# A change to a kernel

A Trainium2 kernel in raw Bass. Each change is traced through the code before it is run; then its result is given, and at the end why.

## The inputs

The reference program's inputs, by name, type and shape:

~~~text
x: float32 [4, 256, 256]
fside_BxSxS_0: float32 [4, 256, 256]
cond_512: float32 [4, 64]
L0_cond_w: float32 [256]
L0_cond_u: float32 [256]
L0_ffn_w_router: float32 [256]
L0_ffn_wq: float32 [256, 2048]
L0_ffn_bq: float32 [2048]
L0_ffn_wk: float32 [256, 1024]
L0_ffn_bk: float32 [1024]
L0_ffn_wv: float32 [256, 1024]
L0_ffn_bv: float32 [1024]
L0_ffn_wo: float32 [2048, 256]
L0_ffn_w_gate: float32 [256, 1024]
L0_ffn_w_up: float32 [256, 1024]
L0_ffn_w_down: float32 [1024, 256]
L0_ffn_ln1_w: float32 [256]
L0_ffn_ln2_w: float32 [256]
L1_cond_w: float32 [256]
L1_cond_u: float32 [256]
L1_ffn_gate_w: float32 [256, 64]
L1_ffn_bias: float32 [64]
L1_ffn_w_gate: float32 [64, 256, 96]
L1_ffn_w_up: float32 [64, 256, 96]
L1_ffn_w_down: float32 [64, 96, 256]
L1_ffn_ws_gate: float32 [256, 96]
L1_ffn_ws_up: float32 [256, 96]
L1_ffn_ws_down: float32 [96, 256]
L2_cond_w: float32 [256]
L2_cond_u: float32 [256]
L2_ffn_gate_w: float32 [8, 256]
L2_ffn_w_up: float32 [704, 256]
L2_ffn_w_gate: float32 [704, 256]
L2_ffn_w_down: float32 [256, 704]
L2_ffn_up_A: float32 [8, 16, 256]
L2_ffn_up_B: float32 [8, 704, 16]
L2_ffn_gate_A: float32 [8, 16, 256]
L2_ffn_gate_B: float32 [8, 704, 16]
L2_ffn_down_A: float32 [8, 16, 704]
L2_ffn_down_B: float32 [8, 256, 16]
L3_cond_w: float32 [256]
L3_cond_u: float32 [256]
L3_ffn_w_gating: float32 [2, 256, 1024]
L3_ffn_w_linear: float32 [1024, 256]
~~~

## The kernel

This version passes the check below. Parts that the changes do not touch are left out, as marked.

~~~python
from contextlib import ExitStack
import numpy as np
import concourse.bass as bass
import concourse.mybir as mybir
F32, BF16, U32, I32, I16 = (mybir.dt.float32, mybir.dt.bfloat16, mybir.dt.uint32, mybir.dt.int32, mybir.dt.int16)
ALU = mybir.AluOpType
ACT = mybir.ActivationFunctionType
AX = mybir.AxisListType
P = 128
B, T, C = 4, 256, 256
N = B * T
CT = C // P
NT = N // P
TD = 64
LAYERS = 4
CHUNK = 512
NCH = N // CHUNK
TOP = T // 8
HD, NH, NKV = 128, 16, 8
QK = NH + NKV
F0 = 1024
F0T = F0 // P
PICKED = -3e38
NOWHERE = 3e38
E1, K1, F1, G1, KG1 = 64, 6, 96, 8, 4
CAP = 2 * (2 * 128 * K1 // E1)
SLOTS = E1 * CAP
ST = SLOTS // P
GE = 8
NG = E1 // GE
GS = GE * CAP
GT = GS // P
ROW = C + E1
XRING = 12
LOW = -1e30
E2, R2, H2 = 8, 16, 704
H2T = (H2 + P - 1) // P
H2W = [min(P, H2 - i * P) for i in range(H2T)]
F3 = 1024
F3T = F3 // P
# ... lines 41 to 43 left out
K_ID, K_IOTA, K_DESC = 0, P, P + N
K_CAUS = K_DESC + N
K_TAB = K_CAUS + P
TABW = 192
K_JM = K_TAB + 2 * TABW
K_BB = K_JM + TOP
K_EM = K_BB + 1
K_W = K_EM + ST * E1
V_W, V_U, V_WR, V_LN1, V_LN2 = 0, 8, 16, 18, 20
V_TINY, V_CAP = 22, 23
V_N = 24
EUK_MAX = float(np.exp(np.float32(30.0)))
DEN_MIN = 1e-8
def build(nc, I, out):
    ctx = ExitStack()
    with ctx:
        def sb(name, shape, dt=F32):
            return ctx.enter_context(nc.sbuf_tensor(name, shape, dt))
        sems = {}
        def S(name):
            if name not in sems:
                sems[name] = ctx.enter_context(nc.semaphore(name))
            return sems[name]
        xT, kT, ekT, ekvT, cT = (sb(n, [P, CT, N]) for n in ("xT", "kT", "ekT", "ekvT", "cT"))
        ratio = [sb(f"ratio{i}", [P, CT, N]) for i in range(2)]
# ... lines 69 to 72 left out
        vecs = sb("vecs", [P, V_N])
        tsum, tf, dsc, nosc = (sb(n, [P, B]) for n in ("tsum", "tf", "dsc", "nosc"))
        dw = sb("dw", [P, 2 * LAYERS])
        dec = sb("dec", [P, 2 * LAYERS, B])
        AC = 25780
        arena = sb("arena", [P, AC])
        bank = [ctx.enter_context(nc.psum_tensor(f"bank{i}", [P, CHUNK], F32)) for i in range(8)]
        scratch = nc.dram_tensor("token_rows", [N + 1, ROW], F32, kind="Internal").ap()
        slotd = nc.dram_tensor("slot_tokens", [E1, CAP], F32, kind="Internal").ap()
        ident = const[:, K_ID:K_ID + P]
        iota = const[:, K_IOTA:K_IOTA + N]
# ... lines 84 to 86 left out
        jmask = const[:, K_JM:K_JM + TOP]
        bbase = const[:, K_BB:K_BB + 1]
        emask = const[:, K_EM:K_EM + ST * E1].rearrange("p (t e) -> p t e", e=E1)
        def at(off, *dims, rows=P):
            n = int(np.prod(dims))
            assert off + n <= AC, (off, dims)
            v = arena[0:rows, off:off + n]
            if len(dims) == 2:
                v = v.rearrange("p (a b) -> p a b", b=dims[1])
            if len(dims) == 3:
                v = v.rearrange("p (a b c) -> p a b c", b=dims[1], c=dims[2])
            return v
# ... lines 99 to 106 left out
        su0 = at(o, F0T, P); hm0 = at(o + 1024, F0T, P); o += 3072
        rot_a, rot_b = at(o, CHUNK), at(o + 512, CHUNK); o += 1024
        spread4 = at(o - 1024, P, rows=B)
        vtok = at(o, NKV, HD); o += 1024
        qkT = at(o, QK, P); oT0 = at(o, NH, P); o += 3072
        bias8 = at(o, 512, rows=8); o += 512
        xs, xn, ao, x1, dl, sq = (at(o + i * C, C) for i in range(6)); o += 6 * C
        hT0 = h2T0 = at(o, CT, P); o += CT * P
        cs = at(o, TABW); o += TABW
        wbat = at(o, CT, B * B); o += CT * B * B
        scr = at(o, T, rows=B); top4 = at(o + 256, TOP, rows=B); m8a = at(o + 288, 8, rows=B)
        vsel = at(o + 296, TOP); o += 352
# ... lines 119 to 121 left out
        GW = GE * (2 * CT * F1 + C)
# ... lines 123 to 125 left out
        xg = at(o, XRING, ROW)
        sc1, sb1, tm1, mk1, w1 = (at(o + i * 512, NT, E1) for i in range(5))
        hi4, lo4 = at(o + 2560, 64, 4), at(o + 2816, 64, 4)
        hi2, mi2, lo2 = (at(o + 3072 + 128 * i, 64, 2) for i in range(3)); o += XRING * ROW
        xgT = [at(o + 768 * i, CT, GS) for i in range(2)]; ctok1 = at(o, NT, C); o += 1536
        outT1 = at(o, CT, GS); o += 768
        st1 = [at(o + GT * N // 2 * i, GT * N // 2).bitcast(BF16).rearrange("p (t n) -> p t n", n=N) for i in range(2)]
        o += GT * N
        PW = 3 * GT * C // 2
        part1 = [at(o, PW).bitcast(BF16).rearrange("p (s t c) -> p s t c", s=3, t=GT)]; val1 = at(o, N, rows=E1); o += 1536
        sg1, h1 = at(o, GS, rows=F1), at(o + GS, GS, rows=F1); zrow = at(o, ROW, rows=1); o += 2 * GS
        shg, shh = at(o, N, rows=F1), at(o + N, N, rows=F1); wsel = at(o, ST // 2, E1)
        part1.append(at(o + ST // 2 * E1, PW).bitcast(BF16).rearrange("p (s t c) -> p s t c", s=3, t=GT)); o += 2 * N
        gw1 = at(o, CT, E1); o += CT * E1
        wsg, wsu = at(o, CT, F1), at(o + CT * F1, CT, F1); o += 2 * CT * F1
        wsd = at(o, C, rows=F1); o += C
        bias1 = at(o, E1); o += E1
        outw = at(o, GT, C)
        gs1, m8b = at(o, NT, G1), at(o + 64, NT, 8); o += 256
        gmk, gpn = at(o + 256, 64), at(o + 320, 64); o += 384
        m8c = at(o, NT, 8); o += 192
# ... lines 147 to 149 left out
        tokf, toki, wslot = at(o, ST), at(o + ST, ST), at(o + 2 * ST, ST); o += 3 * ST
# ... lines 151 to 155 left out
        wdn2, adn, bdn = at(5120, H2T, C), at(6656, H2T, P), at(7424, C)
        wg3 = at(7680, CT * F3).bitcast(BF16).rearrange("p (a b) -> p a b", a=CT)
        o = 10240
        zu, zg = at(o, N), at(o + N, N); lbuf = [at(o + 512 * i, 512) for i in range(8)]; o += 4096
        mt2, cw2 = at(o - 2048, N, rows=2 + 2 * E2), at(o - 1024, N, rows=2)
        spread2 = at(o + 2 * N, 2, P, rows=2 + 2 * E2)
        m1b, m2b, c1b, c2b = (at(o + N * i, N) for i in range(4)); o += 4 * N
        zu1, zud, zg1, zgd = (at(o + N * i, N) for i in range(4)); o += 4 * N
        lg2, v82, i82, i82f = (at(o + 64 * i, NT, E2) for i in range(4)); o += 256
        oh2 = at(o, NT, 2 + 2 * E2); o += NT * (2 + 2 * E2)
        s2 = at(o, 16, rows=2); gw2 = at(o + 16, CT, E2); o += 32
        wl3 = at(o, F3T * C // 2).bitcast(BF16).rearrange("p (a b) -> p a b", b=C); o += F3T * C // 2
        assert o <= AC, o
        c8 = wA[:, 0, :].bitcast(BF16).rearrange("p (a b) -> p a b", a=CT)
        mg3, tmp3 = wB, wD
        low3 = wA[:, 1, :].bitcast(BF16).rearrange("p (a b) -> p a b", a=CT)
        nan3 = ekvT[:, 1, 0:CHUNK].bitcast(BF16).rearrange("p (a b) -> p a b", a=CT)
        def pair3(t, ct, off):
            return t[:, ct, off:off + CHUNK].bitcast(BF16).rearrange("p (a b) -> p a b", a=2)
# ... lines 175 to 182 left out
        def l2bufs(it):
            return lbuf[0], lbuf[1], lbuf[3 + (it % 2)], lbuf[2], lbuf[5 + (it % 2)], lbuf[7]
# ... lines 185 to 207 left out
            def experts(g):
                if g >= 2:
                    sp.wait_ge(S("ffn1_done"), g - 1)
                r = ring[g % 2]
                e = slice(g * GE, (g + 1) * GE)
                sp.dma_start(r["g"], I["w_gate1"][:, e, :]).then_inc(S(f"ring{g % 2}_in"), 16)
                sp.dma_start(r["u"], I["w_up1"][:, e, :]).then_inc(S(f"ring{g % 2}_in"), 16)
                sp.dma_start(r["d"], I["w_down1"][:, e, :]).then_inc(S(f"ring{g % 2}_in"), 16)
# ... lines 216 to 251 left out
        def _(pool):
            steps = [0]
            def step(ins):
                steps[0] += 1
                ins.then_inc(S("pool_step"), 1)
                pool.wait_ge(S("pool_step"), steps[0])
# ... lines 258 to 268 left out
            for t in range(ST):
                if t >= XRING:
                    pool.wait_ge(S("xgT_done"), (t - XRING) // GT + 1)
                    pool.wait_ge(S("wslot_ready"), 1)
                g.indirect_dma_start(xg[:, t % XRING, :], None, scratch[:, :],
                                     bass.IndirectOffsetOnAxis(ap=toki[:, t:t + 1].bitcast(U32), axis=0)
                                     ).then_inc(S(f"gather{t // GT % 4}"), 16)
# ... lines 276 to 292 left out
        def _(act):
            steps = [0]
            def step(ins):
                steps[0] += 1
                ins.then_inc(S("act_step"), 1)
                act.wait_ge(S("act_step"), steps[0])
            s = nc.scalar
            def euk(l):
                for ct in range(CT):
                    u = vecs[:, V_U + 2 * l + ct:V_U + 2 * l + ct + 1]
                    if l == 0:
                        s.activation(ratio[1][:, ct, :], kT[:, ct, :], ACT.Exp, bias=u).then_inc(S("euk_ready"), 1)
                    else:
                        act.wait_ge(S("den_summed"), CT * (l - 1) + ct + 1)
                        s.activation(wD[:, ct, :], kT[:, ct, :], ACT.Exp, bias=u).then_inc(S("euk_ready"), 1)
            def guess_log(l):
                act.wait_ge(S("den_ready"), l)
                s.activation(ratio[l % 2][:], wC[:], ACT.Ln, bias=vecs[:, V_TINY:V_TINY + 1]).then_inc(S("guess_step"), 1)
            def guess_cut(l):
                act.wait_ge(S("guess_step"), 2 * l + 1)
                s.activation(ratio[l % 2][:], ratio[l % 2][:], ACT.Relu, bias=vecs[:, V_CAP:V_CAP + 1]).then_inc(S("guess_step"), 1)
            def guess_exp(l):
                act.wait_ge(S("guess_step"), 2 * l + 2)
                s.activation(ratio[l % 2][:], ratio[l % 2][:], ACT.Exp, bias=vecs[:, V_CAP:V_CAP + 1],
                             scale=-1.0).then_inc(S("guess_ready"), 1)
            def gate(l):
                for ct in range(CT):
                    if l == 0:
                        act.wait_ge(S("x_in"), 16)
                    else:
                        act.wait_ge(S(f"x{l}_ready"), 2 * ct + 2)
                    s.activation(cT[:, ct, :], xT[:, ct, :], ACT.Sigmoid).then_inc(S("sig_ready"), 1)
            def gate3(ch):
                cc = slice(ch * CHUNK, (ch + 1) * CHUNK)
                act.wait_ge(S("x3_ready"), 2 * ch + 2)
                s.activation(cT[:, :, cc], xT[:, :, cc], ACT.Sigmoid).then_inc(S("sig3_ready"), 1)
# ... lines 329 to 338 left out
            for j in range(4):
                ct, ch = divmod(j, NCH)
                act.wait_ge(S("den0_done"), j + 1)
                last = s.activation(ratio[0][:, ct, ch * CHUNK:(ch + 1) * CHUNK], bank[j][:], ACT.Ln, bias=vecs[:, V_TINY:V_TINY + 1])
            last.then_inc(S("guess_step"), 1)
            guess_cut(0)
            guess_exp(0)
            for j in range(4):
                act.wait_ge(S("ctr0_done"), j + 1)
# ... lines 348 to 354 left out
            act.wait_ge(S("score0_ready"), 1)
            s.activation(col0[:, 8:9], col0[:, 2:3], ACT.Sigmoid).then_inc(S("gate0_ready"), 1)
            guess_log(1)
            guess_cut(1)
            guess_exp(1)
            for j in range(2):
                act.wait_ge(S("qkv_done"), 7 + j)
# ... lines 362 to 390 left out
                s.copy(shh[:, j * CHUNK:(j + 1) * CHUNK], bank[j][0:F1, :]).then_inc(S("shu_read"), 1)
            euk(2)
            guess_log(2)
            guess_cut(2)
            guess_exp(2)
            for g in range(NG):
                for ct in range(CT):
                    act.wait_ge(S("xgT_done"), g + 1)
                    if g >= 2:
                        act.wait_ge(S("gu1_done"), g - 1)
                    s.copy(xgT[g % 2][:, ct, :], bank[6 + ct][:, 0:GS]).then_inc(S("xgT_ready"), 1)
                if g == 4:
                    euk(3)
                if g == 6:
                    guess_log(3)
                if g == 7:
                    guess_cut(3)
                    guess_exp(3)
                act.wait_ge(S("gu1_done"), g + 1)
                if g >= 1:
                    act.wait_ge(S("h1_ready"), g)
                s.activation(sg1, bank[4][0:F1, 0:GS], ACT.Silu).then_inc(S("sg1_ready"), 1)
                for ct in range(CT):
                    act.wait_ge(S("ffn1_done"), g + 1)
                    if g >= 1:
                        act.wait_ge(S("outtr_done"), g)
                    s.copy(outT1[:, ct, :], bank[6 + ct][:, 0:GS]).then_inc(S("outT_ready"), 1)
            gate(2)
            for i in range(4):
                z, j = divmod(i, 2)
                act.wait_ge(S("z2_done"), i + 1)
# ... lines 422 to 460 left out
        def _(dve):
            steps = [0]
            def step(ins):
                steps[0] += 1
                ins.then_inc(S("dve_step"), 1)
                dve.wait_ge(S("dve_step"), steps[0])
            v = nc.vector
            def back(buf, ct, b, lo, hi):
                return buf[:, ct, b * T + lo:b * T + hi][:, ::-1]
            def both_ways(l, ct, b, fwd, bwd, x):
                d = dec[:, 2 * l + ct, b:b + 1].to_broadcast([P, T])
                v.tensor_tensor_scan(fwd[:, ct, b * T:(b + 1) * T], d, x[:, ct, b * T:(b + 1) * T], 0.0, ALU.mult, ALU.add)
                return v.tensor_tensor_scan(back(bwd, ct, b, 0, T - 1), back(x, ct, b, 1, T), d[:, 0:T - 1], 0.0, ALU.add, ALU.mult)
            def last_tokens(bwd):
                v.memset(bwd[:].rearrange("p c (b t) -> p c b t", b=B)[:, :, :, T - 1], 0.0)
            def den_scans(l, ct, b):
                both_ways(l, ct, b, wC, wD, ekT).then_inc(S("den_scans"), 1)
            def num_scans(l, ct, b):
                both_ways(l, ct, b, wA, wB, ekvT).then_inc(S("num_scans"), 1)
            def den_sum(l, ct):
                dve.wait_ge(S("den_scans"), 8 * l + 4 * ct + 4)
                v.tensor_tensor(wC[:, ct, :], wC[:, ct, :], wD[:, ct, :], ALU.add).then_inc(S("den_summed"), 1)
            def den(l, ct):
                dve.wait_ge(S("euk_ready"), CT * l + ct + 1)
                dve.wait_ge(S("den_summed"), CT * (l - 1) + ct + 1)
                last = v.scalar_tensor_tensor(wC[:, ct, :], wD[:, ct, :], EUK_MAX, wC[:, ct, :], ALU.min, ALU.add)
                if ct == CT - 1:
                    last.then_inc(S("den_ready"), 1)
            def num_sum(l, ct):
                dve.wait_ge(S("num_scans"), 8 * l + 4 * ct + 4)
                v.tensor_tensor(wA[:, ct, :], wA[:, ct, :], wB[:, ct, :], ALU.add).then_inc(S("quot_terms"), 1)
            def num_own(l, ct):
                v.scalar_tensor_tensor(wD[:, ct, :], wD[:, ct, :], EUK_MAX, kT[:, ct, :], ALU.min, ALU.mult).then_inc(S("num_own"), 1)
            def num(l, ct):
                dve.wait_ge(S("num_own"), CT * l + ct + 1)
                dve.wait_ge(S("quot_terms"), 3 * CT * (l - 1) + ct + 1)
                v.tensor_tensor(wA[:, ct, :], wA[:, ct, :], wD[:, ct, :], ALU.add).then_inc(S("quot_terms"), 1)
            def newton(l, ct):
                y, t = ratio[l % 2][:, ct, :], wC[:, ct, :]
                dve.wait_ge(S("guess_ready"), l + 1)
                step(v.scalar_tensor_tensor(t, t, DEN_MIN, y, ALU.max, ALU.mult))
                v.scalar_tensor_tensor(t, t, -2.0, y, ALU.add, ALU.mult).then_inc(S("quot_terms"), 1)
            def quotient(l):
                dve.wait_ge(S("quot_terms"), 3 * CT * l)
                for b in range(B):
                    last = v.scalar_tensor_tensor(ratio[l % 2][:, :, b * T:(b + 1) * T], wA[:, :, b * T:(b + 1) * T],
                                                  nosc[:, b:b + 1], wC[:, :, b * T:(b + 1) * T], ALU.mult, ALU.mult)
                last.then_inc(S("ratio_ready"), 1)
            def cond(l):
                dve.wait_ge(S("ratio_ready"), l)
                for ct in range(CT):
                    dve.wait_ge(S("sig_ready"), 2 * l + ct + 1)
                    v.tensor_tensor(cT[:, ct, :], cT[:, ct, :], ratio[l % 2][:, ct, :], ALU.mult).then_inc(S("c_ready"), 1)
# ... lines 514 to 589 left out
            def sumsq(x, c):
                step(v.tensor_tensor(sq, x, x, ALU.mult))
                step(v.reduce_sum(col0[:, c:c + 1], sq, AX.X))
                v.tensor_scalar(col0[:, c:c + 1], col0[:, c:c + 1], 1.0 / C, 1e-6, ALU.mult, ALU.add).then_inc(S("ssq0"), 1)
# ... lines 594 to 737 left out
            dve.wait_ge(S("slotT_done"), 1)
            step(v.tensor_scalar(tokf, bank[4][:, 0:ST], -1.0, float(N), ALU.mult, ALU.add))
            v.tensor_copy(toki.bitcast(U32), tokf).then_inc(S("toki_ready"), 1)
            def slot_weights(h):
                for t in range(4):
                    dve.wait_ge(S(f"gather{t}"), 16 * GT * (h + 1))
                if h == 0:
                    dve.wait_ge(S("shdown_done"), 1)
                step(v.tensor_tensor(wsel, xg[:, :, C:ROW], emask[:, h * XRING:(h + 1) * XRING, :], ALU.mult))
                v.reduce_sum(wslot[:, h * XRING:(h + 1) * XRING], wsel, AX.X).then_inc(S("wslot_ready"), 1)
                dve.wait_ge(S("wslot_ready"), h + 1)
            dve.wait_ge(S("gather0"), 16 * GT)
            for ct in range(CT):
                for b in range(B):
                    num_scans(2, ct, b)
            slot_weights(0)
            for g in range(NG):
                if g == 4:
                    slot_weights(1)
                dve.wait_ge(S("sg1_ready"), g + 1)
                if g >= 1:
                    dve.wait_ge(S("ffn1_done"), g)
                v.tensor_tensor(h1, sg1, bank[5][0:F1, 0:GS], ALU.mult).then_inc(S("h1_ready"), 1)
                if g >= 2:
                    dve.wait_ge(S("scat1_done"), (g - 1) * GT)
                for t in range(GT):
                    i = g * GT + t
                    v.tensor_scalar(st1[g % 2][:, t, :], iota, tokf[:, i:i + 1], None, ALU.is_equal).then_inc(S("st1_ready"), 1)
                if g == 0:
                    num_sum(2, 0)
                    num_sum(2, 1)
                    num_own(2, 0)
                if g == 1:
                    newton(2, 0)
                    newton(2, 1)
                if g == 2:
                    dve.wait_ge(S("ratio_ready"), 2)
                    last_tokens(wD)
                    den_scans(3, 0, 0)
                    den_scans(3, 0, 1)
                    den_scans(3, 0, 2)
                if g == 3:
                    den_scans(3, 1, 2)
                    den_scans(3, 1, 3)
                    den_sum(3, 0)
                if g == 4:
                    num_scans(3, 0, 2)
                    num_scans(3, 0, 3)
                    num_scans(3, 1, 0)
                if g == 5:
                    den(3, 0)
                    den(3, 1)
                if g == 6:
                    num_own(3, 0)
                    num_own(3, 1)
                dve.wait_ge(S("outtr_done"), g + 1)
                for t0, t1_, bk in ((0, 2, 4), (2, 3, 5)):
                    n = t1_ - t0
                    i = g * GT + t0
                    v.tensor_tensor(outw[:, t0:t1_, :], bank[bk][:, 0:n * C].rearrange("p (a c) -> p a c", a=n),
                                    wslot[:, i:i + n].unsqueeze(2).to_broadcast([P, n, C]), ALU.mult).then_inc(S("out1_ready"), 1)
                dve.wait_ge(S("out1_ready"), 2 * g + 2)
                for s_ in range(2):
                    step(v.tensor_copy(part1[g % 2][:, s_, :, :], outw))
                    step(v.tensor_tensor(outw, outw, part1[g % 2][:, s_, :, :], ALU.subtract))
                v.tensor_copy(part1[g % 2][:, 2, :, :], outw).then_inc(S("part1_ready"), 1)
                dve.wait_ge(S("part1_ready"), g + 1)
                if g == 0:
                    num_own(2, 1)
                    num(2, 0)
                    num(2, 1)
                if g == 1:
                    quotient(2)
                if g == 2:
                    den_scans(3, 0, 3)
                    den_scans(3, 1, 0)
                    den_scans(3, 1, 1)
                if g == 3:
                    den_sum(3, 1)
                    num_scans(3, 0, 0)
                    num_scans(3, 0, 1)
                if g == 4:
                    num_scans(3, 1, 1)
                    num_scans(3, 1, 2)
                    num_scans(3, 1, 3)
                if g == 5:
                    num_sum(3, 0)
                    num_sum(3, 1)
                if g == 6:
                    num(3, 0)
                    num(3, 1)
            newton(3, 0)
            newton(3, 1)
            quotient(3)
            for i in range(4):
                ct, ch = divmod(i, 2)
                if i == 0:
                    dve.wait_ge(S("scat1_done"), ST)
                xx = xT[:, ct, ch * CHUNK:(ch + 1) * CHUNK]
                v.tensor_tensor(xx, xx, bank[i][:], ALU.add).then_inc(S("x2_ready"), 1)
            cond(2)
            dve.wait_ge(S("logit2_done"), 1)
            step(v.tensor_copy(lg2, bank[4][:, 0:NT * E2].rearrange("p (t e) -> p t e", e=E2)))
            for t in range(NT):
# ... lines 842 to 860 left out
            def masks(k):
                for j in range(2):
                    dve.wait_ge(S("mb2_done"), 2 * k + j + 1)
                    v.tensor_scalar((m1b, m2b)[k][:, j * CHUNK:(j + 1) * CHUNK], bank[4 + 2 * k + j][:], 2.0, None,
                                    ALU.mult).then_inc(S("mb2_ready"), 1)
                dve.wait_ge(S("mb2_ready"), 2 * k + 2)
# ... lines 867 to 938 left out
            def out3(ch):
                for ct in range(CT):
                    dve.wait_ge(S("y3_ready"), 2 * ch + ct + 1)
                    if ch:
                        dve.wait_ge(S(f"stored{ct}"), 16)
                    v.tensor_tensor(r3[ct], xT[:, ct, ch * CHUNK:(ch + 1) * CHUNK], y3[ct], ALU.add).then_inc(S("out_ready"), 1)
# ... lines 945 to 965 left out
        def _(pe):
            mm, tr = nc.tensor.matmul, nc.tensor.transpose
            def tokens_to_rows(banks, layer):
                for i in range(NT):
                    bk = bank[banks[i // 2]]
                    for ct in range(CT):
                        o_ = (i % 2) * C + ct * P
                        last = tr(bk[:, o_:o_ + P], cT[:, ct, i * P:(i + 1) * P], ident)
                    if i % 2:
                        last.then_inc(S(f"ctr{layer}_done"), 1)
# ... lines 976 to 1014 left out
            def rows_to_channels(n):
                pe.wait_ge(S("xn_ready"), n + 1)
                for ct in range(CT):
                    last = tr(bank[6][:, ct * P:(ct + 1) * P], xn[:, ct * P:(ct + 1) * P], ident)
                last.then_inc(S("xnT_done"), 1)
# ... lines 1020 to 1112 left out
            def rows_in(g):
                pe.wait_ge(S(f"gather{g % 4}"), 16 * GT * (g // 4 + 1))
                if g == 0:
                    pe.wait_ge(S("v48_ready"), 1)
                else:
                    pe.wait_ge(S("outT_ready"), 2 * g)
                for t in range(GT):
                    i = g * GT + t
                    for ct in range(CT):
                        last = tr(bank[6 + ct][:, t * P:(t + 1) * P], xg[:, i % XRING, ct * P:(ct + 1) * P], ident)
                last.then_inc(S("xgT_done"), 1)
            def gate_up(g):
                r = ring[g % 2]
                pe.wait_ge(S(f"ring{g % 2}_in"), 48 * (g // 2 + 1))
                pe.wait_ge(S("xgT_ready"), 2 * g + 2)
                if g == 0:
                    pe.wait_ge(S("toki_ready"), 1)
                    pe.wait_ge(S("shg_ready"), 2)
                else:
                    pe.wait_ge(S("out1_ready"), 2 * g)
                for bk, w in ((4, r["g"]), (5, r["u"])):
                    for e in range(GE):
                        for ct in range(CT):
                            last = mm(bank[bk][0:F1, e * CAP:(e + 1) * CAP], w[:, e, ct * F1:(ct + 1) * F1],
                                      xgT[g % 2][:, ct, e * CAP:(e + 1) * CAP], start=(ct == 0), stop=(ct == CT - 1))
                last.then_inc(S("gu1_done"), 1)
            def down(g):
                r = ring[g % 2]
                pe.wait_ge(S("h1_ready"), g + 1)
                for e in range(GE):
                    for ct in range(CT):
                        last = mm(bank[6 + ct][:, e * CAP:(e + 1) * CAP], r["d"][:, e, ct * P:(ct + 1) * P],
                                  h1[:, e * CAP:(e + 1) * CAP], start=True, stop=True)
                last.then_inc(S("ffn1_done"), 1)
            def rows_out(g):
                pe.wait_ge(S("outT_ready"), 2 * g + 2)
                for t in range(GT):
                    for ct in range(CT):
                        last = tr(bank[4 + t // 2][:, (t % 2) * C + ct * P:(t % 2) * C + (ct + 1) * P],
                                  outT1[:, ct, t * P:(t + 1) * P], ident)
                last.then_inc(S("outtr_done"), 1)
            def scatter(g, t):
                i = g * GT + t
                pe.wait_ge(S("st1_ready"), i + 1)
                pe.wait_ge(S("part1_ready"), g + 1)
                for ct in range(CT):
                    for s_ in range(3):
                        for ch in range(NCH):
                            last = mm(bank[2 * ct + ch][:], part1[g % 2][:, s_, t, ct * P:(ct + 1) * P],
                                      st1[g % 2][:, t, ch * CHUNK:(ch + 1) * CHUNK], start=False, stop=(i == ST - 1 and s_ == 2))
                last.then_inc(S("scat1_done"), 1)
            rows_in(0)
            for g in range(NG):
                gate_up(g)
                if g:
                    scatter(g - 1, 0)
                    scatter(g - 1, 1)
                down(g)
                if g:
                    scatter(g - 1, 2)
                rows_out(g)
                if g < NG - 1:
                    rows_in(g + 1)
            for t in range(GT):
                scatter(NG - 1, t)
            pe.wait_ge(S("c_ready"), 4)
            pe.wait_ge(S("gw2_in"), 16)
            for i in range(NT):
                for ct in range(CT):
                    last = mm(bank[4][:, i * E2:(i + 1) * E2], cT[:, ct, i * P:(i + 1) * P], gw2[:, ct, :],
                              start=(ct == 0), stop=(ct == CT - 1))
            last.then_inc(S("logit2_done"), 1)
# ... lines 1185 to 1203 left out
            def weights_to_rows():
                pe.wait_ge(S("cw2_ready"), 1)
                for i in range(4):
                    k, j = divmod(i, 2)
                    pe.wait_ge(S("mb2_ready"), i + 1)
                    mm(bank[4 + i][:], ident[0:2, k:k + 1].to_broadcast([2, P]), cw2[:, j * CHUNK:(j + 1) * CHUNK],
                       start=True, stop=True).then_inc(S("cb2_done"), 1)
# ... lines 1211 to 1247 left out
            NI = NCH * H2T
# ... lines 1249 to 1265 left out
            def gu3(it):
                ch, f = divmod(it, F3T)
                cc = slice(ch * CHUNK, (ch + 1) * CHUNK)
                pe.wait_ge(S("c8_ready"), ch + 1)
                if it >= 2:
                    pe.wait_ge(S("u3_ready"), it - 1)
                for bk, o_ in ((bank[2 * (it % 2)], 0), (bank[2 * (it % 2) + 1], F3)):
                    for ct in range(CT):
                        last = mm(bk[:], wg3[:, ct, o_ + f * P:o_ + (f + 1) * P], c8[:, ct, cc], start=(ct == 0), stop=(ct == CT - 1))
                last.then_inc(S("gu3_done"), 1)
            def down3(pair):
                ch, p = divmod(pair, F3T // 2)
                pe.wait_ge(S("q3_ready"), pair + 1)
                for h in range(2):
                    f = 2 * p + h
                    for ct in range(CT):
                        last = mm(bank[4 + 2 * ch + ct][:], wl3[:, f, ct * P:(ct + 1) * P], q3[pair % 2][:, h, :],
                                  start=(f == 0), stop=(f == F3T - 1))
                last.then_inc(S("down3_done"), 1)
# ... lines 1285 to 1308 left out
def kernel(**inp):
# ... lines 1310 to 1312 left out
    def halves(w):
        return np.ascontiguousarray(w.reshape(-1, P, w.shape[1]).transpose(1, 0, 2))
    def cols(v):
        return v.reshape(CT, P).T
# ... lines 1317 to 1348 left out
    for name, x in arr.items():
        maps["in_" + name] = np.ascontiguousarray(x)
        aps[name] = nc.dram_tensor("in_" + name, list(x.shape), mybir.dt.from_np(x.dtype), kind="ExternalInput").ap()
    out = nc.dram_tensor("out_x", [P, CT, N], F32, kind="ExternalOutput").ap()
# ... lines 1353 to 1357 left out
~~~

## The check

Each version is built for the chip and then run in the instruction-level simulator with its race detector on. The run must end, and the outputs must be finite and agree with the reference within bounds. A version can fail by a data race, a semaphore race, a deadlock, NaN or inf, wrong values, a read of memory that it has not written, or a refusal by the build. The simulator fills memory that was never written with NaN and refuses most reads of bytes that still belong to an earlier tile.

## Change 1, to the kernel above

~~~diff
--- before.py
+++ after.py
@@ -3,6 +3,7 @@
 import concourse.bass as bass
 import concourse.mybir as mybir
 F32, BF16, U32, I32, I16 = (mybir.dt.float32, mybir.dt.bfloat16, mybir.dt.uint32, mybir.dt.int32, mybir.dt.int16)
+F32R = mybir.dt.float32r
 ALU = mybir.AluOpType
 ACT = mybir.ActivationFunctionType
 AX = mybir.AxisListType
@@ -32,6 +33,7 @@
 GT = GS // P
 ROW = C + E1
 XRING = 12
+RRING = 4
 LOW = -1e30
 E2, R2, H2 = 8, 16, 704
 H2T = (H2 + P - 1) // P
@@ -74,8 +76,13 @@
         tsum, tf, dsc, nosc = (sb(n, [P, B]) for n in ("tsum", "tf", "dsc", "nosc"))
         dw = sb("dw", [P, 2 * LAYERS])
         dec = sb("dec", [P, 2 * LAYERS, B])
-        AC = 25780
+        AC, A2 = 20660, 5120
         arena = sb("arena", [P, AC])
+        early = nc.sbuf_tensor("early", [P, A2], F32)
+        arena2 = early.__enter__()
+        early.__exit__(None, None, None)
+        onehot1 = sb("onehot1", [P, GT, N], F32R)
+        rows1 = sb("rows1", [P, RRING, 2, C], F32R)
         bank = [ctx.enter_context(nc.psum_tensor(f"bank{i}", [P, CHUNK], F32)) for i in range(8)]
         scratch = nc.dram_tensor("token_rows", [N + 1, ROW], F32, kind="Internal").ap()
         slotd = nc.dram_tensor("slot_tokens", [E1, CAP], F32, kind="Internal").ap()
@@ -87,10 +94,11 @@
         jmask = const[:, K_JM:K_JM + TOP]
         bbase = const[:, K_BB:K_BB + 1]
         emask = const[:, K_EM:K_EM + ST * E1].rearrange("p (t e) -> p t e", e=E1)
-        def at(off, *dims, rows=P):
+        def at(off, *dims, rows=P, buf=None):
+            buf = arena if buf is None else buf
             n = int(np.prod(dims))
-            assert off + n <= AC, (off, dims)
-            v = arena[0:rows, off:off + n]
+            assert off + n <= (AC if buf is arena else A2), (off, dims)
+            v = buf[0:rows, off:off + n]
             if len(dims) == 2:
                 v = v.rearrange("p (a b) -> p a b", b=dims[1])
             if len(dims) == 3:
@@ -107,12 +115,12 @@
         su0 = at(o, F0T, P); hm0 = at(o + 1024, F0T, P); o += 3072
         rot_a, rot_b = at(o, CHUNK), at(o + 512, CHUNK); o += 1024
         spread4 = at(o - 1024, P, rows=B)
-        vtok = at(o, NKV, HD); o += 1024
-        qkT = at(o, QK, P); oT0 = at(o, NH, P); o += 3072
-        bias8 = at(o, 512, rows=8); o += 512
+        vtok = at(0, NKV, HD, buf=arena2)
+        qkT = at(1024, QK, P, buf=arena2); oT0 = at(1024, NH, P, buf=arena2)
+        bias8 = at(4096, 512, rows=8, buf=arena2)
+        cs = at(4608, TABW, buf=arena2)
         xs, xn, ao, x1, dl, sq = (at(o + i * C, C) for i in range(6)); o += 6 * C
         hT0 = h2T0 = at(o, CT, P); o += CT * P
-        cs = at(o, TABW); o += TABW
         wbat = at(o, CT, B * B); o += CT * B * B
         scr = at(o, T, rows=B); top4 = at(o + 256, TOP, rows=B); m8a = at(o + 288, 8, rows=B)
         vsel = at(o + 296, TOP); o += 352
@@ -126,21 +134,16 @@
         xg = at(o, XRING, ROW)
         sc1, sb1, tm1, mk1, w1 = (at(o + i * 512, NT, E1) for i in range(5))
         hi4, lo4 = at(o + 2560, 64, 4), at(o + 2816, 64, 4)
-        hi2, mi2, lo2 = (at(o + 3072 + 128 * i, 64, 2) for i in range(3)); o += XRING * ROW
+        hi2, mi2, lo2 = (at(o + 3072 + 128 * i, 64, 2) for i in range(3)); zrow = at(o + 3456, ROW, rows=1); o += XRING * ROW
         xgT = [at(o + 768 * i, CT, GS) for i in range(2)]; ctok1 = at(o, NT, C); o += 1536
         outT1 = at(o, CT, GS); o += 768
-        st1 = [at(o + GT * N // 2 * i, GT * N // 2).bitcast(BF16).rearrange("p (t n) -> p t n", n=N) for i in range(2)]
-        o += GT * N
-        PW = 3 * GT * C // 2
-        part1 = [at(o, PW).bitcast(BF16).rearrange("p (s t c) -> p s t c", s=3, t=GT)]; val1 = at(o, N, rows=E1); o += 1536
-        sg1, h1 = at(o, GS, rows=F1), at(o + GS, GS, rows=F1); zrow = at(o, ROW, rows=1); o += 2 * GS
-        shg, shh = at(o, N, rows=F1), at(o + N, N, rows=F1); wsel = at(o, ST // 2, E1)
-        part1.append(at(o + ST // 2 * E1, PW).bitcast(BF16).rearrange("p (s t c) -> p s t c", s=3, t=GT)); o += 2 * N
+        shg, shh = at(o, N, rows=F1), at(o + N, N, rows=F1)
+        val1 = at(o, N, rows=E1); wsel = at(o + N, GT, E1); o += 2 * N
+        sg1, h1 = at(o, GS, rows=F1), at(o + GS, GS, rows=F1)
         gw1 = at(o, CT, E1); o += CT * E1
         wsg, wsu = at(o, CT, F1), at(o + CT * F1, CT, F1); o += 2 * CT * F1
         wsd = at(o, C, rows=F1); o += C
         bias1 = at(o, E1); o += E1
-        outw = at(o, GT, C)
         gs1, m8b = at(o, NT, G1), at(o + 64, NT, 8); o += 256
         gmk, gpn = at(o + 256, 64), at(o + 320, 64); o += 384
         m8c = at(o, NT, 8); o += 192
@@ -156,15 +159,16 @@
         wdn2, adn, bdn = at(5120, H2T, C), at(6656, H2T, P), at(7424, C)
         wg3 = at(7680, CT * F3).bitcast(BF16).rearrange("p (a b) -> p a b", a=CT)
         o = 10240
-        zu, zg = at(o, N), at(o + N, N); lbuf = [at(o + 512 * i, 512) for i in range(8)]; o += 4096
-        mt2, cw2 = at(o - 2048, N, rows=2 + 2 * E2), at(o - 1024, N, rows=2)
+        zu, zg = at(o, N), at(o + N, N); o += 2 * N
+        lbuf = [at(512 * i, 512, buf=arena2) for i in range(8)]
+        mt2, cw2 = at(2048, N, rows=2 + 2 * E2, buf=arena2), at(3072, N, rows=2, buf=arena2)
         spread2 = at(o + 2 * N, 2, P, rows=2 + 2 * E2)
         m1b, m2b, c1b, c2b = (at(o + N * i, N) for i in range(4)); o += 4 * N
         zu1, zud, zg1, zgd = (at(o + N * i, N) for i in range(4)); o += 4 * N
-        lg2, v82, i82, i82f = (at(o + 64 * i, NT, E2) for i in range(4)); o += 256
+        lg2, v82, i82, i82f = (at(4736 + 64 * i, NT, E2) for i in range(4))
         oh2 = at(o, NT, 2 + 2 * E2); o += NT * (2 + 2 * E2)
         s2 = at(o, 16, rows=2); gw2 = at(o + 16, CT, E2); o += 32
-        wl3 = at(o, F3T * C // 2).bitcast(BF16).rearrange("p (a b) -> p a b", b=C); o += F3T * C // 2
+        wl3 = at(4096, F3T * C // 2, buf=arena2).bitcast(BF16).rearrange("p (a b) -> p a b", b=C)
         assert o <= AC, o
         c8 = wA[:, 0, :].bitcast(BF16).rearrange("p (a b) -> p a b", a=CT)
         mg3, tmp3 = wB, wD
@@ -269,7 +273,7 @@
             for t in range(ST):
                 if t >= XRING:
                     pool.wait_ge(S("xgT_done"), (t - XRING) // GT + 1)
-                    pool.wait_ge(S("wslot_ready"), 1)
+                    pool.wait_ge(S("wslot_ready"), (t - XRING) // GT + 1)
                 g.indirect_dma_start(xg[:, t % XRING, :], None, scratch[:, :],
                                      bass.IndirectOffsetOnAxis(ap=toki[:, t:t + 1].bitcast(U32), axis=0)
                                      ).then_inc(S(f"gather{t // GT % 4}"), 16)
@@ -308,11 +312,12 @@
             def guess_log(l):
                 act.wait_ge(S("den_ready"), l)
                 s.activation(ratio[l % 2][:], wC[:], ACT.Ln, bias=vecs[:, V_TINY:V_TINY + 1]).then_inc(S("guess_step"), 1)
-            def guess_cut(l):
-                act.wait_ge(S("guess_step"), 2 * l + 1)
-                s.activation(ratio[l % 2][:], ratio[l % 2][:], ACT.Relu, bias=vecs[:, V_CAP:V_CAP + 1]).then_inc(S("guess_step"), 1)
+            def guess_cut(l, ct):
+                act.wait_ge(S("guess_step"), 3 * l + 1)
+                s.activation(ratio[l % 2][:, ct, :], ratio[l % 2][:, ct, :], ACT.Relu,
+                             bias=vecs[:, V_CAP:V_CAP + 1]).then_inc(S("guess_step"), 1)
             def guess_exp(l):
-                act.wait_ge(S("guess_step"), 2 * l + 2)
+                act.wait_ge(S("guess_step"), 3 * l + 3)
                 s.activation(ratio[l % 2][:], ratio[l % 2][:], ACT.Exp, bias=vecs[:, V_CAP:V_CAP + 1],
                              scale=-1.0).then_inc(S("guess_ready"), 1)
             def gate(l):
@@ -322,6 +327,12 @@
                     else:
                         act.wait_ge(S(f"x{l}_ready"), 2 * ct + 2)
                     s.activation(cT[:, ct, :], xT[:, ct, :], ACT.Sigmoid).then_inc(S("sig_ready"), 1)
+            def gate2():
+                for i in range(4):
+                    ct, ch = divmod(i, 2)
+                    cc = slice(ch * CHUNK, (ch + 1) * CHUNK)
+                    act.wait_ge(S("x2_ready"), i + 1)
+                    s.activation(cT[:, ct, cc], xT[:, ct, cc], ACT.Sigmoid).then_inc(S("sig_ready"), 1)
             def gate3(ch):
                 cc = slice(ch * CHUNK, (ch + 1) * CHUNK)
                 act.wait_ge(S("x3_ready"), 2 * ch + 2)
@@ -341,7 +352,8 @@
                 act.wait_ge(S("den0_done"), j + 1)
                 last = s.activation(ratio[0][:, ct, ch * CHUNK:(ch + 1) * CHUNK], bank[j][:], ACT.Ln, bias=vecs[:, V_TINY:V_TINY + 1])
             last.then_inc(S("guess_step"), 1)
-            guess_cut(0)
+            guess_cut(0, 0)
+            guess_cut(0, 1)
             guess_exp(0)
             for j in range(4):
                 act.wait_ge(S("ctr0_done"), j + 1)
@@ -355,7 +367,8 @@
             act.wait_ge(S("score0_ready"), 1)
             s.activation(col0[:, 8:9], col0[:, 2:3], ACT.Sigmoid).then_inc(S("gate0_ready"), 1)
             guess_log(1)
-            guess_cut(1)
+            guess_cut(1, 0)
+            guess_cut(1, 1)
             guess_exp(1)
             for j in range(2):
                 act.wait_ge(S("qkv_done"), 7 + j)
@@ -391,31 +404,45 @@
                 s.copy(shh[:, j * CHUNK:(j + 1) * CHUNK], bank[j][0:F1, :]).then_inc(S("shu_read"), 1)
             euk(2)
             guess_log(2)
-            guess_cut(2)
+            guess_cut(2, 0)
+            guess_cut(2, 1)
             guess_exp(2)
-            for g in range(NG):
+            def rows_in(g):
                 for ct in range(CT):
                     act.wait_ge(S("xgT_done"), g + 1)
                     if g >= 2:
                         act.wait_ge(S("gu1_done"), g - 1)
                     s.copy(xgT[g % 2][:, ct, :], bank[6 + ct][:, 0:GS]).then_inc(S("xgT_ready"), 1)
+            rows_in(0)
+            for g in range(NG):
+                act.wait_ge(S("gu1_done"), g + 1)
+                if g >= 1:
+                    act.wait_ge(S("h1_ready"), g)
+                s.activation(sg1, bank[4][0:F1, 0:GS], ACT.Silu).then_inc(S("sg1_ready"), 1)
                 if g == 4:
                     euk(3)
                 if g == 6:
                     guess_log(3)
+                    guess_cut(3, 0)
                 if g == 7:
-                    guess_cut(3)
+                    guess_cut(3, 1)
                     guess_exp(3)
-                act.wait_ge(S("gu1_done"), g + 1)
-                if g >= 1:
-                    act.wait_ge(S("h1_ready"), g)
-                s.activation(sg1, bank[4][0:F1, 0:GS], ACT.Silu).then_inc(S("sg1_ready"), 1)
                 for ct in range(CT):
                     act.wait_ge(S("ffn1_done"), g + 1)
                     if g >= 1:
                         act.wait_ge(S("outtr_done"), g)
                     s.copy(outT1[:, ct, :], bank[6 + ct][:, 0:GS]).then_inc(S("outT_ready"), 1)
-            gate(2)
+                if g < NG - 1:
+                    rows_in(g + 1)
+                for t in range(GT):
+                    i = g * GT + t
+                    act.wait_ge(S("outtr_done"), g + 1)
+                    act.wait_ge(S("wslot_ready"), g + 1)
+                    if i >= RRING:
+                        act.wait_ge(S("scat1_done"), i - RRING + 1)
+                    s.activation(rows1[:, i % RRING, 0, :], bank[4 + t // 2][:, (t % 2) * C:(t % 2 + 1) * C], ACT.Copy,
+                                 scale=wslot[:, i:i + 1]).then_inc(S("high1_ready"), 1)
+            gate2()
             for i in range(4):
                 z, j = divmod(i, 2)
                 act.wait_ge(S("z2_done"), i + 1)
@@ -738,104 +765,103 @@
             dve.wait_ge(S("slotT_done"), 1)
             step(v.tensor_scalar(tokf, bank[4][:, 0:ST], -1.0, float(N), ALU.mult, ALU.add))
             v.tensor_copy(toki.bitcast(U32), tokf).then_inc(S("toki_ready"), 1)
-            def slot_weights(h):
-                for t in range(4):
-                    dve.wait_ge(S(f"gather{t}"), 16 * GT * (h + 1))
-                if h == 0:
-                    dve.wait_ge(S("shdown_done"), 1)
-                step(v.tensor_tensor(wsel, xg[:, :, C:ROW], emask[:, h * XRING:(h + 1) * XRING, :], ALU.mult))
-                v.reduce_sum(wslot[:, h * XRING:(h + 1) * XRING], wsel, AX.X).then_inc(S("wslot_ready"), 1)
-                dve.wait_ge(S("wslot_ready"), h + 1)
+            def slot_weights(g):
+                dve.wait_ge(S(f"gather{g % 4}"), 16 * GT * (g // 4 + 1))
+                i = g * GT
+                step(v.tensor_tensor(wsel, xg[:, i % XRING:i % XRING + GT, C:ROW], emask[:, i:i + GT, :], ALU.mult))
+                v.reduce_sum(wslot[:, i:i + GT], wsel, AX.X).then_inc(S("wslot_ready"), 1)
+                dve.wait_ge(S("wslot_ready"), g + 1)
+            def slot_onehot(g, t):
+                i = g * GT + t
+                if g >= 1:
+                    dve.wait_ge(S("scat1_done"), i - GT + 1)
+                v.tensor_scalar(onehot1[:, t, :], iota, tokf[:, i:i + 1], None, ALU.is_equal).then_inc(S("onehot1_ready"), 1)
+            def slot_rest(g, t):
+                i = g * GT + t
+                dve.wait_ge(S("high1_ready"), i + 1)
+                v.scalar_tensor_tensor(rows1[:, i % RRING, 1, :], bank[4 + t // 2][:, (t % 2) * C:(t % 2 + 1) * C], wslot[:, i:i + 1],
+                                       rows1[:, i % RRING, 0, :].bitcast(F32), ALU.mult, ALU.subtract).then_inc(S("rows1_ready"), 1)
             dve.wait_ge(S("gather0"), 16 * GT)
             for ct in range(CT):
                 for b in range(B):
                     num_scans(2, ct, b)
-            slot_weights(0)
+            dve.wait_ge(S("shdown_done"), 1)
             for g in range(NG):
-                if g == 4:
-                    slot_weights(1)
                 dve.wait_ge(S("sg1_ready"), g + 1)
                 if g >= 1:
                     dve.wait_ge(S("ffn1_done"), g)
                 v.tensor_tensor(h1, sg1, bank[5][0:F1, 0:GS], ALU.mult).then_inc(S("h1_ready"), 1)
-                if g >= 2:
-                    dve.wait_ge(S("scat1_done"), (g - 1) * GT)
-                for t in range(GT):
-                    i = g * GT + t
-                    v.tensor_scalar(st1[g % 2][:, t, :], iota, tokf[:, i:i + 1], None, ALU.is_equal).then_inc(S("st1_ready"), 1)
+                slot_onehot(g, 0)
+                slot_weights(g)
                 if g == 0:
                     num_sum(2, 0)
                     num_sum(2, 1)
                     num_own(2, 0)
                 if g == 1:
                     newton(2, 0)
-                    newton(2, 1)
                 if g == 2:
+                    quotient(2)
                     dve.wait_ge(S("ratio_ready"), 2)
                     last_tokens(wD)
                     den_scans(3, 0, 0)
-                    den_scans(3, 0, 1)
-                    den_scans(3, 0, 2)
                 if g == 3:
+                    den_scans(3, 1, 0)
+                    den_scans(3, 1, 1)
                     den_scans(3, 1, 2)
-                    den_scans(3, 1, 3)
-                    den_sum(3, 0)
                 if g == 4:
+                    num_scans(3, 0, 0)
+                    num_scans(3, 0, 1)
                     num_scans(3, 0, 2)
-                    num_scans(3, 0, 3)
-                    num_scans(3, 1, 0)
                 if g == 5:
                     den(3, 0)
                     den(3, 1)
+                    num_scans(3, 1, 2)
                 if g == 6:
                     num_own(3, 0)
                     num_own(3, 1)
-                dve.wait_ge(S("outtr_done"), g + 1)
-                for t0, t1_, bk in ((0, 2, 4), (2, 3, 5)):
-                    n = t1_ - t0
-                    i = g * GT + t0
-                    v.tensor_tensor(outw[:, t0:t1_, :], bank[bk][:, 0:n * C].rearrange("p (a c) -> p a c", a=n),
-                                    wslot[:, i:i + n].unsqueeze(2).to_broadcast([P, n, C]), ALU.mult).then_inc(S("out1_ready"), 1)
-                dve.wait_ge(S("out1_ready"), 2 * g + 2)
-                for s_ in range(2):
-                    step(v.tensor_copy(part1[g % 2][:, s_, :, :], outw))
-                    step(v.tensor_tensor(outw, outw, part1[g % 2][:, s_, :, :], ALU.subtract))
-                v.tensor_copy(part1[g % 2][:, 2, :, :], outw).then_inc(S("part1_ready"), 1)
-                dve.wait_ge(S("part1_ready"), g + 1)
+                    num(3, 0)
+                slot_onehot(g, 1)
+                for t in range(GT):
+                    slot_rest(g, t)
+                slot_onehot(g, 2)
                 if g == 0:
                     num_own(2, 1)
                     num(2, 0)
                     num(2, 1)
                 if g == 1:
-                    quotient(2)
+                    newton(2, 1)
                 if g == 2:
+                    den_scans(3, 0, 1)
+                    den_scans(3, 0, 2)
                     den_scans(3, 0, 3)
-                    den_scans(3, 1, 0)
-                    den_scans(3, 1, 1)
                 if g == 3:
+                    den_scans(3, 1, 3)
+                    den_sum(3, 0)
                     den_sum(3, 1)
-                    num_scans(3, 0, 0)
-                    num_scans(3, 0, 1)
                 if g == 4:
+                    num_scans(3, 0, 3)
+                    num_scans(3, 1, 0)
                     num_scans(3, 1, 1)
-                    num_scans(3, 1, 2)
+                if g == 5:
                     num_scans(3, 1, 3)
-                if g == 5:
                     num_sum(3, 0)
                     num_sum(3, 1)
                 if g == 6:
-                    num(3, 0)
                     num(3, 1)
             newton(3, 0)
             newton(3, 1)
-            quotient(3)
             for i in range(4):
                 ct, ch = divmod(i, 2)
-                if i == 0:
-                    dve.wait_ge(S("scat1_done"), ST)
+                dve.wait_ge(S("scat1_done"), ST - 1 + ct)
                 xx = xT[:, ct, ch * CHUNK:(ch + 1) * CHUNK]
                 v.tensor_tensor(xx, xx, bank[i][:], ALU.add).then_inc(S("x2_ready"), 1)
-            cond(2)
+            dve.wait_ge(S("ratio_ready"), 2)
+            for i in range(4):
+                ct, ch = divmod(i, 2)
+                cc = slice(ch * CHUNK, (ch + 1) * CHUNK)
+                dve.wait_ge(S("sig_ready"), 2 * CT + i + 1)
+                v.tensor_tensor(cT[:, ct, cc], cT[:, ct, cc], ratio[0][:, ct, cc], ALU.mult).then_inc(S("c_ready"), 1)
+            quotient(3)
             dve.wait_ge(S("logit2_done"), 1)
             step(v.tensor_copy(lg2, bank[4][:, 0:NT * E2].rearrange("p (t e) -> p t e", e=E2)))
             for t in range(NT):
@@ -1129,8 +1155,10 @@
                     pe.wait_ge(S("toki_ready"), 1)
                     pe.wait_ge(S("shg_ready"), 2)
                 else:
-                    pe.wait_ge(S("out1_ready"), 2 * g)
+                    pe.wait_ge(S("rows1_ready"), GT * (g - 1) + 2)
                 for bk, w in ((4, r["g"]), (5, r["u"])):
+                    if g and bk == 5:
+                        pe.wait_ge(S("rows1_ready"), GT * g)
                     for e in range(GE):
                         for ct in range(CT):
                             last = mm(bank[bk][0:F1, e * CAP:(e + 1) * CAP], w[:, e, ct * F1:(ct + 1) * F1],
@@ -1151,33 +1179,38 @@
                         last = tr(bank[4 + t // 2][:, (t % 2) * C + ct * P:(t % 2) * C + (ct + 1) * P],
                                   outT1[:, ct, t * P:(t + 1) * P], ident)
                 last.then_inc(S("outtr_done"), 1)
-            def scatter(g, t):
+            def scatter(g, t, ct):
                 i = g * GT + t
-                pe.wait_ge(S("st1_ready"), i + 1)
-                pe.wait_ge(S("part1_ready"), g + 1)
-                for ct in range(CT):
-                    for s_ in range(3):
-                        for ch in range(NCH):
-                            last = mm(bank[2 * ct + ch][:], part1[g % 2][:, s_, t, ct * P:(ct + 1) * P],
-                                      st1[g % 2][:, t, ch * CHUNK:(ch + 1) * CHUNK], start=False, stop=(i == ST - 1 and s_ == 2))
-                last.then_inc(S("scat1_done"), 1)
+                pe.wait_ge(S("onehot1_ready"), i + 1)
+                pe.wait_ge(S("rows1_ready"), i + 1)
+                for part in range(2):
+                    for ch in range(NCH):
+                        last = mm(bank[2 * ct + ch][:], rows1[:, i % RRING, part, ct * P:(ct + 1) * P],
+                                  onehot1[:, t, ch * CHUNK:(ch + 1) * CHUNK], start=False, stop=(i == ST - 1 and part == 1))
+                return last
+            def scatter_tile(g, t):
+                scatter(g, t, 0)
+                scatter(g, t, 1).then_inc(S("scat1_done"), 1)
             rows_in(0)
             for g in range(NG):
                 gate_up(g)
                 if g:
-                    scatter(g - 1, 0)
-                    scatter(g - 1, 1)
+                    scatter_tile(g - 1, 0)
                 down(g)
                 if g:
-                    scatter(g - 1, 2)
-                rows_out(g)
+                    scatter_tile(g - 1, 1)
                 if g < NG - 1:
                     rows_in(g + 1)
-            for t in range(GT):
-                scatter(NG - 1, t)
-            pe.wait_ge(S("c_ready"), 4)
+                rows_out(g)
+                if g:
+                    scatter_tile(g - 1, 2)
+            for ct in range(CT):
+                for t in range(GT):
+                    last = scatter(NG - 1, t, ct)
+                last.then_inc(S("scat1_done"), GT - 1 if ct == 0 else 1)
             pe.wait_ge(S("gw2_in"), 16)
             for i in range(NT):
+                pe.wait_ge(S("c_ready"), 2 + CT + i // 4 + 1)
                 for ct in range(CT):
                     last = mm(bank[4][:, i * E2:(i + 1) * E2], cT[:, ct, i * P:(i + 1) * P], gw2[:, ct, :],
                               start=(ct == 0), stop=(ct == CT - 1))
~~~

### Trace

1. Hunks in order.
- New names `F32R`, `RRING = 4`.
- `AC` 25780 to 20660. `early` [P, 5120] is allocated and released at once, kept as `arena2`; `onehot1` [P,3,1024] and `rows1` [P,4,2,256], float32r, are allocated next.
- `at` takes `buf`; `vtok`, `qkT`, `oT0`, `bias8`, `cs` move to `arena2`.
- Layer 1: `zrow` moves into the `xg` range; `st1`, `part1`, `outw` go; `val1` aliases `shg`, `wsel` aliases `shh`; `sg1`, `h1` take an offset without advancing `o`.
- Layer 2/3: `lbuf`, `mt2`, `cw2`, `wl3` in `arena2`; `lg2..i82f` at 4736.
- Pool: `wslot_ready` wait per group.
- ScalarE: `guess_cut` per ct (`guess_step` 3 per layer), `gate2`, reordered loop, Copy into `rows1[..,0,:]` from banks 4/5 (`high1_ready`).
- VectorE: `slot_weights`, `slot_onehot`, `slot_rest`, moved scans, new tail.
- TensorE: `gate_up` waits on `rows1_ready`, new `scatter`, `rows_in(g+1)` before `rows_out(g)`, new `c_ready` waits.

2. Constants: CAP = 2·(1536//64) = 48, SLOTS 3072, ST 24, NG 8, GS 384, GT 3. `onehot1` 3072 plus `rows1` 2048 words is 5120 = A2; 20660 + 5120 = 25780, so SBUF does not grow if the pair takes the released range. They then alias `arena2`: layer 0 uses, layer 1 float32r uses, then `lbuf`/`mt2`/`wl3`. The `wl3` load and the layer 2 writers are left out (constants, cond3, down2, gu2, round_weights) and are not guessed at.

3. `sg1`/`h1` cover 768 words; `gw1` 128, `wsg`/`wsu` 384, `wsd` 256 sum to 768. Is `wsd` still live when `h1` is written? `dve.wait_ge(S("shdown_done"), 1)` precedes the loop, so `h1` and `wsel` are covered. `sg1` (gw1, wsg, part of wsu) is written after `gu1_done` ≥ 1, and `gate_up(0)` follows the shared matmuls on TensorE, where matmuls complete in program order per the Trainium skill, "TensorE: Matmul & The Clock Gate".

4. `guess_step`: layer 0 Ln gives 1, cuts 2 and 3, exp waits 3; layer 3 log gives 10, cuts wait 10, exp waits 12. The counts agree. `c_ready`: 4 after cond(0), cond(1); the tail adds (ct,ch) = (0,0),(0,1),(1,0),(1,1) as 5..8. Token tile i<4 waits `2 + CT + 0 + 1` = 5, but reads both ct of chunk 0; ct 1 chunk 0 is increment 7. Tiles 4..7 wait 6 and need 8. The logit matmul can read `cT[:,1,...]` while ScalarE or VectorE still writes it: a race, reached only after the expert loop ends.

5. Does the loop close, given one buffer per t in `onehot1`? TensorE order: g=0: `rows_in(0)`, gate_up(0), down(0), rows_in(1), rows_out(0). g=1: gate_up(1), scatter_tile(0,0), down(1), scatter_tile(0,1), rows_in(2), rows_out(1), scatter_tile(0,2).
VectorE g=1: h1 needs `sg1_ready` 2, `ffn1_done` 1. `slot_onehot(1,0)`: i=3, `scat1_done` ≥ 1, given by scatter_tile(0,0), which needs onehot 1 and rows1 1 from g=0. `slot_onehot(1,1)`: ≥ 2, after down(1), which needs h1 2. `slot_rest(1,t)` needs `high1_ready` 4,5,6. ScalarE i=3 needs `outtr_done` 2; i=4 `scat1_done` ≥ 1; i=5 ≥ 2. `slot_onehot(1,2)` needs ≥ 3, scatter_tile(0,2) after rows_out(1); scatter_tile(0,2)'s own waits need only g=0 products. No cycle at g=1.

6. Banks 6/7. rows_in(1) waits `outT_ready` ≥ 2, so the copies of down(0) are done. down(g) writes banks 6/7 after `h1_ready` g+1, behind gate_up(g), which waited `xgT_ready` 2g+2. ScalarE's `rows_in(g+1)` waits `xgT_done` g+2; TensorE's needs gather(g+1), whose Pool waits are `xgT_done` and `wslot_ready` ≥ g−2 for g ≥ 3, long met. ScalarE's outT copy waits `outtr_done` g before overwriting `outT1`. Closed.

7. Last trips. `scat1_done` is 21 after scatter_tile(6,2); the tail adds 2 then 1: 23, 24, matching `ST - 1 + ct`. ScalarE g=7: i=21,22,23 wait 18,19,20, from g=6 and g=7 scatters placed before rows_out(7) or earlier; scatter_tile(6,1) gives 20. `slot_onehot(7,2)` waits 21. All met. Layer 3 chain: den_sum(3,·) at g=3, euk(3) at ScalarE g=4 waits `den_summed` 5,6, den(3) at g=5, guess_log(3) at g=6 waits `den_ready` 3. `quot_terms` for layer 3 starts from 12: num_sum gives 13,14, num waits 13,14. For layer 2: base 6, num_sum 7,8, num 9,10, newton 11,12, quotient(2) waits 12. No deadlock appears.

8. Does euk(3) or last_tokens(wD) clash with layer 2? `last_tokens(wD)` follows `ratio_ready` 2; cond(l) waits `ratio_ready` l, so quotient(2) brings it to 2. den_scans(3) overwrite wC after that wait. guess_log(3) writes ratio[1], read by cond(1) long before. Ordered.

9. PSUM banks 4/5 in the new split. `rows_out` puts t=0,1 in bank 4, t=2 in bank 5. ScalarE reads `bank[4 + t // 2]` for t=0 (columns 0:256), increments `high1_ready` to 1, then for t=1 reads bank 4 columns 256:512. Its waits for i=1 are `outtr_done` 1 and `wslot_ready` 1, already met; i<4 has no `scat1_done` wait. VectorE `slot_rest(0,0)` waits only `high1_ready` ≥ 1 and reads bank 4 columns 0:256, all 128 partitions. Is ScalarE's t=1 read ordered against it? No `rows1_ready` wait exists on ScalarE, and VectorE does not wait for `high1_ready` 2. Both become ready on the same event. The Trainium skill, "PSUM — Partial Sum Buffer", states that a ScalarE read and a VectorE read of one bank and quadrant collide even on disjoint columns, raising an error with wrong data. In the old code only VectorE read the bank at this point. The unordered pair is present in group 0 and every group after.

10. Writes after reads on banks 4/5: gate_up(g) waits `rows1_ready` 3(g−1)+2 before bank 4 and 3g before bank 5; each `slot_rest` followed its ScalarE read, so both readers are done. rows_out(g) follows down(g), which waited for h1, hence the Silu and h1 reads. Closed. The logits in bank 4 follow the tail scatter, which waited rows1 24.

11. Operands. `slot_rest` has one PSUM tensor input, one SBUF input and a pointer scalar: legal. Both matmul operands are float32r and written as float32r; on engine writes of float32r the Trainium skill does not say. `rows1` slot i%4 is guarded by `scat1_done` ≥ i−3, except at the tail, where no later writer exists in this loop. `wslot` reads follow `wslot_ready`.

12. Ranking. No deadlock and no space growth. The first fault in the printed lines is the unordered ScalarE/VectorE pair on bank 4 at group 0 (step 9); the second is the too-low `c_ready` wait before the logit matmuls (step 4), an unordered read of `cT[:,1,:]` on every schedule. The forecast is a data race, from either place.

Verdict before the run: it fails with a data race (chance of passing: 6 in 100).

### Result

The version failed with a data race.

~~~text
PsumBankConflict: PSUM bank conflict (core 0): DVE READ(bank4) and the earlier Activation READ(bank4) both use PSUM bank 4, partitions 0-31, and nothing orders them: the earlier instruction is Activation instruction #79 and engine DVE is only synchronized with Activation instructions through #78.
Prior Instruction I-498 : ACT Activation wait:S[wslot_ready]>=1 out=[dt.float32r@rows1_set+512:[[2048, 128], [1, 256]]] in=[dt.float32@bank4_set+256:[[512, 128], [1, 256]], 0, dt.float32@arena_set+20337:[[20660, 128], [1, 1]], 0] func=ActivationFunctionType.Copy  update:S[high1_ready]++1
Current Instruction I-1452 : DVE TensorScalarPtr wait:S[high1_ready]>=1 out=[dt.float32r@rows1_set+256:[[2048, 128], [1, 256]]] in=[dt.float32@bank4_set:[[512, 128], [1, 256]], dt.float32@arena_set+20336:[[20660, 128], [1, 1]], dt.float32@rows1_set:[[2048, 128], [1, 256]]] op0=AluOpType.mult reverse0=False op1=AluOpType.subtract reverse1=False apply_transpose=False is_tensor_scalar_addr=False is_scalar_tensor_tensor=True is_tensor_tensor_scan=False negate_second_output=False  update:S[rows1_ready]++1
~~~

## Trying a fix

Step 9 found this fault: I-1452, `slot_rest(0, 0)` on VectorE, waits only for `high1_ready` 1 while I-498, ScalarE's copy for t=1, reads the other half of bank 4. The repair makes t=0 await both copies out of bank 4.

~~~diff
--- before.py
+++ after.py
@@ -779,5 +779,5 @@
             def slot_rest(g, t):
                 i = g * GT + t
-                dve.wait_ge(S("high1_ready"), i + 1)
+                dve.wait_ge(S("high1_ready"), g * GT + (2 if t < 2 else 3))
                 v.scalar_tensor_tensor(rows1[:, i % RRING, 1, :], bank[4 + t // 2][:, (t % 2) * C:(t % 2 + 1) * C], wslot[:, i:i + 1],
                                        rows1[:, i % RRING, 0, :].bitcast(F32), ALU.mult, ALU.subtract).then_inc(S("rows1_ready"), 1)
~~~

Both ScalarE reads of bank 4 now precede either VectorE read. The t=1 copy needs at most `scat1_done` 3g-2, from `scatter_tile(g - 1, 0)` before `down(g)`, so no cycle arises. Step 4's count looks wrong: the old wait of 4 implies `c_ready` stood at 2 before layer 2, making 5 and 6 right. The main risk is left-out code that orders `arena2` and `val1` aliases. Chance of passing: 80 in 100.

The patched version passed the check.

The run confirms that the wait removes the reported conflict and that no other fault shows in the check; the patched version was not run on a chip. It cures the fault. It adds order only for t=0, since t=1 and t=2 wait for the same counts as before. It gives up the overlap of VectorE's t=0 subtraction with ScalarE's t=1 copy, which was the fault itself. The `c_ready` waits stay unchanged.

## Why change 1 failed

The rule is in the Trainium skill, "PSUM — Partial Sum Buffer": two engines may not access one bank and quadrant at once, even as readers of disjoint columns. The skill reports error 1004 and wrong read data when such reads overlap, so a chip could meet this fault too (not run). In the original kernel only VectorE read banks 4 and 5 between `rows_out` and the next `gate_up`.

The trace in hindsight. The forecast was right. Step 9 decided it and named the reported pair.

Step 4's "the logit matmul can read `cT[:,1,...]`" unordered, repeated in step 12 as "on every schedule", is false. The patched version keeps that wait and passes. Step 4's base "4 after `cond(0)`, `cond(1)`" rested on left-out lines. The old `cond(2)` adds two, so a base of 4 would have let the old wait of 4 pass before `cond(2)` wrote `cT`, yet that kernel passes. `quotient` waits `3 * CT * l`, so layer 0 likely takes another path. With a base of 2, the tail gives 3 to 6, and the waits 5 and 6 match ct 1 of each chunk.

The build accepted the float32r writes left open in step 11; chip behaviour is not run.

To carry over. When the evacuation of a PSUM bank is split between ScalarE and VectorE, list every access to that bank by any engine and check that a semaphore orders each cross-engine pair that shares a 32-partition quadrant. Reads of disjoint columns need that order too.
